# Splitting the first-row scaling by convolution group and moving the first tokens of row 1 to the Vector engine

A Trainium2 kernel in raw Bass, reviewed for correctness before it was run.

## The reference

~~~python
import numpy as np
import jax
import jax.numpy as jnp
def _softmax(x, axis=-1):
    return jax.nn.softmax(x, axis=axis)
def _gelu(x):
    return jax.nn.gelu(x, approximate=True)
def _silu(x):
    return jax.nn.silu(x)
def _sigmoid(x):
    return jax.nn.sigmoid(x)
def _layernorm(x, axis=-1, eps=1e-05):
    m = jnp.mean(x, axis=axis, keepdims=True)
    v = jnp.var(x, axis=axis, keepdims=True)
    return (x - m) / jnp.sqrt(v + eps)
def _scatter_add(tgt, idx, src, axis=0):
    return tgt.at[idx].add(src)
def _segment_sum(src, seg, n):
    return jax.ops.segment_sum(src, seg, n)
kernel_name = 'mk_vit_tower_cls_d1_tok_img512_r4_086c2f'
def setup_inputs(seed: int=0):
    np.random.seed(seed)
    _w = jnp.asarray
    def _rec_inputs():
        import jax
        import jax.numpy as jnp
        _rk = jax.random.key(seed)
        x = -0.000190493 + 0.999948 * jax.random.normal(jax.random.fold_in(_rk, 1), (64, 2, 104, 104), jnp.float32)
        cls_tok = 0.02 * jax.random.normal(jax.random.fold_in(_rk, 5), (1, 1, 128), jnp.float32)
        return (x, cls_tok)
    x, cls_tok = _rec_inputs()
    def _L0_tok_setup():
        import jax, jax.numpy as jnp
        import numpy as np
        HP = 4
        PATCH = 8
        EPS = 1e-07
        def _shifts(x):
            h, w = (x.shape[2], x.shape[3])
            pad2 = ((0, 0), (0, 0))
            left_up = jnp.pad(x[:, :, HP:, :w - HP], pad2 + ((0, HP), (HP, 0)))
            right_up = jnp.pad(x[:, :, HP:, HP:], pad2 + ((0, HP), (0, HP)))
            left_down = jnp.pad(x[:, :, :h - HP, :w - HP], pad2 + ((HP, 0), (HP, 0)))
            right_down = jnp.pad(x[:, :, :h - HP, HP:], pad2 + ((HP, 0), (0, HP)))
            return (left_up, right_up, left_down, right_down)
        key = jax.random.key(seed)
        k1, k2, k3, k4 = jax.random.split(key, 4)
        B, C, S = (128, 2, 104)
        embed_dim = 128
        x = jax.random.normal(k1, (B, C, S, S), dtype=jnp.float32)
        gamma = 1.0 + 0.05 * jax.random.normal(k2, (10, S, S), dtype=jnp.float32)
        beta = 0.05 * jax.random.normal(k3, (10, S, S), dtype=jnp.float32)
        W = 0.02 * jax.random.normal(k4, (embed_dim, 10, PATCH, PATCH), dtype=jnp.float32)
        b = jnp.zeros((embed_dim,), dtype=jnp.float32)
        return {'x': x, 'gamma': gamma, 'beta': beta, 'W': W, 'b': b}
    _L0_tok_all = _L0_tok_setup()
    _L0_tok_in = {k: v for k, v in _L0_tok_all.items() if k in ('gamma', 'beta', 'W', 'b')}
    del _L0_tok_all
    def _L0_attn_setup():
        import jax, jax.numpy as jnp
        import numpy as np
        from jax import lax
        B, T, D = (16, 1024, 128)
        LR = 0.01
        key = jax.random.key(seed)
        k1, k2, k3, k4 = jax.random.split(key, 4)
        scale = 1.0 / jnp.sqrt(jnp.float32(D))
        return {'x': jax.random.normal(k1, (B, T, D), dtype=jnp.float32), 'Wq': jax.random.normal(k2, (D, D), dtype=jnp.float32) * scale, 'Wk': jax.random.normal(k3, (D, D), dtype=jnp.float32) * scale, 'Wv': jax.random.normal(k4, (D, D), dtype=jnp.float32) * scale, 'memory0': jnp.zeros((D, D), dtype=jnp.float32)}
    _L0_attn_all = _L0_attn_setup()
    _L0_attn_in = {k: v for k, v in _L0_attn_all.items() if k in ('Wq', 'Wk', 'Wv', 'memory0')}
    del _L0_attn_all
    def _L0_ffn_setup():
        import jax, jax.numpy as jnp
        import numpy as np
        MARK_AX = 0
        OP_MUL = 1
        OPCODE_BASE = 2
        ALU_LO, ALU_HI = (64, 80)
        AX_CARRY_LO, AX_CARRY_HI = (96, 112)
        OUTPUT_LO, OUTPUT_HI = (128, 144)
        NIB_A, NIB_B, RESULT, OP_START = (0, 1, 2, 3)
        GE_DIM = 160
        N_POS = 8
        N_LAYERS = 7
        OPCODE = 27
        def _decode_nibble(x16):
            return jnp.argmax(x16 > 0.5, axis=-1).astype(x16.dtype)
        key = jax.random.key(seed)
        k1, k2, k3 = jax.random.split(key, 3)
        x_bd = jax.random.uniform(k1, (4, 2048, 128), dtype=jnp.float32)
        W = jax.random.normal(k2, (N_LAYERS, GE_DIM, GE_DIM), dtype=jnp.float32) * 0.05
        b = jax.random.normal(k3, (N_LAYERS, GE_DIM), dtype=jnp.float32) * 0.01
        return {'x_bd': x_bd, 'W': W, 'b': b}
    _L0_ffn_all = _L0_ffn_setup()
    _L0_ffn_in = {k: v for k, v in _L0_ffn_all.items() if k in ('W', 'b')}
    del _L0_ffn_all
    return {'x': x, 'cls_tok': cls_tok, 'L0_tok_gamma': _L0_tok_in['gamma'], 'L0_tok_beta': _L0_tok_in['beta'], 'L0_tok_W': _L0_tok_in['W'], 'L0_tok_b': _L0_tok_in['b'], 'L0_attn_Wq': _L0_attn_in['Wq'], 'L0_attn_Wk': _L0_attn_in['Wk'], 'L0_attn_Wv': _L0_attn_in['Wv'], 'L0_attn_memory0': _L0_attn_in['memory0'], 'L0_ffn_W': _L0_ffn_in['W'], 'L0_ffn_b': _L0_ffn_in['b']}
def reference(x, cls_tok, L0_tok_gamma, L0_tok_beta, L0_tok_W, L0_tok_b, L0_attn_Wq, L0_attn_Wk, L0_attn_Wv, L0_attn_memory0, L0_ffn_W, L0_ffn_b):
    import jax
    import jax.numpy as jnp
    def _L0_tok_ref(x, gamma, beta, W, b):
        import jax, jax.numpy as jnp
        import numpy as np
        HP = 4
        PATCH = 8
        EPS = 1e-07
        def _shifts(x):
            h, w = (x.shape[2], x.shape[3])
            pad2 = ((0, 0), (0, 0))
            left_up = jnp.pad(x[:, :, HP:, :w - HP], pad2 + ((0, HP), (HP, 0)))
            right_up = jnp.pad(x[:, :, HP:, HP:], pad2 + ((0, HP), (0, HP)))
            left_down = jnp.pad(x[:, :, :h - HP, :w - HP], pad2 + ((HP, 0), (HP, 0)))
            right_down = jnp.pad(x[:, :, :h - HP, HP:], pad2 + ((HP, 0), (0, HP)))
            return (left_up, right_up, left_down, right_down)
        lu, ru, ld, rd = _shifts(x)
        concat = jnp.concatenate((x, lu, ru, ld, rd), axis=1)
        mean = jnp.mean(concat, axis=(1, 2, 3), keepdims=True)
        var = jnp.var(concat, axis=(1, 2, 3), keepdims=True)
        normed = (concat - mean) * jax.lax.rsqrt(var + EPS)
        normed = normed * gamma[None] + beta[None]
        y = jax.lax.conv_general_dilated(normed, W, window_strides=(PATCH, PATCH), padding='VALID', dimension_numbers=('NCHW', 'OIHW', 'NCHW'))
        y = y + b[None, :, None, None]
        B, E = (y.shape[0], y.shape[1])
        y = y.reshape(B, E, -1).transpose(0, 2, 1)
        return y
    def _L0_attn_ref(x, Wq, Wk, Wv, memory0):
        import jax, jax.numpy as jnp
        import numpy as np
        from jax import lax
        B, T, D = (16, 1024, 128)
        LR = 0.01
        q = jnp.einsum('btd,ed->bte', x, Wq)
        k = jnp.einsum('btd,ed->bte', x, Wk)
        v = jnp.einsum('btd,ed->bte', x, Wv)
        qT = jnp.swapaxes(q, 0, 1)
        kT = jnp.swapaxes(k, 0, 1)
        vT = jnp.swapaxes(v, 0, 1)
        def step(S, qkv):
            qt, kt, vt = qkv
            S = S + LR * jnp.einsum('bd,be->de', vt, kt)
            out = jnp.einsum('de,be->bd', S, qt)
            return (S, out)
        _, outs = lax.scan(step, memory0, (qT, kT, vT))
        return jnp.swapaxes(outs, 0, 1)
    def _L0_ffn_ref(x_bd, W, b):
        import jax, jax.numpy as jnp
        import numpy as np
        MARK_AX = 0
        OP_MUL = 1
        OPCODE_BASE = 2
        ALU_LO, ALU_HI = (64, 80)
        AX_CARRY_LO, AX_CARRY_HI = (96, 112)
        OUTPUT_LO, OUTPUT_HI = (128, 144)
        NIB_A, NIB_B, RESULT, OP_START = (0, 1, 2, 3)
        GE_DIM = 160
        N_POS = 8
        N_LAYERS = 7
        OPCODE = 27
        def _decode_nibble(x16):
            return jnp.argmax(x16 > 0.5, axis=-1).astype(x16.dtype)
        B, S, D = x_bd.shape
        mask = (x_bd[..., MARK_AX] >= 0.5) & (x_bd[..., OP_MUL] >= 0.5)
        a_lo = _decode_nibble(x_bd[..., ALU_LO:ALU_LO + 16])
        a_hi = _decode_nibble(x_bd[..., ALU_HI:ALU_HI + 16])
        b_lo = _decode_nibble(x_bd[..., AX_CARRY_LO:AX_CARRY_LO + 16])
        b_hi = _decode_nibble(x_bd[..., AX_CARRY_HI:AX_CARRY_HI + 16])
        op_val = x_bd[..., OPCODE_BASE + OPCODE]
        x_ge = jnp.zeros((B, S, N_POS, GE_DIM), dtype=x_bd.dtype)
        x_ge = x_ge.at[..., 0, NIB_A].set(a_lo)
        x_ge = x_ge.at[..., 1, NIB_A].set(a_hi)
        x_ge = x_ge.at[..., 0, NIB_B].set(b_lo)
        x_ge = x_ge.at[..., 1, NIB_B].set(b_hi)
        x_ge = x_ge.at[..., :, OP_START + OPCODE].set(op_val[..., None])
        h = x_ge
        for i in range(N_LAYERS):
            h = jnp.einsum('bspd,ed->bspe', h, W[i]) + b[i]
            if i < N_LAYERS - 1:
                h = jax.nn.relu(h)
        res_lo = jnp.clip(jnp.round(h[..., 0, RESULT]), 0, 15).astype(jnp.int32)
        res_hi = jnp.clip(jnp.round(h[..., 1, RESULT]), 0, 15).astype(jnp.int32)
        m = mask[..., None].astype(x_bd.dtype)
        add_lo = 2.0 * jax.nn.one_hot(res_lo, 16, dtype=x_bd.dtype) * m
        add_hi = 2.0 * jax.nn.one_hot(res_hi, 16, dtype=x_bd.dtype) * m
        out = x_bd.at[..., OUTPUT_LO:OUTPUT_LO + 16].add(add_lo)
        out = out.at[..., OUTPUT_HI:OUTPUT_HI + 16].add(add_hi)
        return out
    h = _L0_tok_ref(x, L0_tok_gamma, L0_tok_beta, L0_tok_W, L0_tok_b)
    h = jnp.concatenate([jnp.broadcast_to(cls_tok, (h.shape[0], 1, h.shape[2])), h], axis=1)
    h = h + _L0_attn_ref(_layernorm(h, axis=-1), L0_attn_Wq, L0_attn_Wk, L0_attn_Wv, L0_attn_memory0)
    h = h + _L0_ffn_ref(_layernorm(h, axis=-1), L0_ffn_W, L0_ffn_b)
    return h
_drawn_inputs = setup_inputs
def setup_inputs(seed=0):
    import zlib
    import numpy as np
    out = dict(_drawn_inputs(seed))
    spreads = {'L0_tok_b': (0.0, 0.1), 'L0_attn_memory0': (0.0, 0.527)}
    factors = {}
    for name, (base, spread) in spreads.items():
        noise = np.random.default_rng([zlib.crc32(name.encode()), seed]).standard_normal(out[name].shape)
        drawn = base * np.exp(spread * noise) if base else spread * noise
        out[name] = jnp.asarray(drawn.astype(out[name].dtype))
    for name, factor in factors.items():
        out[name] = (out[name] * factor).astype(out[name].dtype)
    return out
~~~

## The kernel before

This version passed the check below.

Parts that the change does not touch are left out, as marked.

~~~python
from contextlib import ExitStack
import concourse.bass as bass
from concourse import mybir
F32 = mybir.dt.float32
F32R = mybir.dt.float32r
ALU = mybir.AluOpType
ACT = mybir.ActivationFunctionType
AX = mybir.AxisListType
P = 128
B = 64
E = 128
S = 104
HALF = 4
N = S // (2 * HALF)
PATCHES = N * N
SHIFTS = 5
LR = 0.01
LN_EPS = 1e-5
TOK_EPS = 1e-7
PIXELS = 2 * SHIFTS * S * S
TILES = (PATCHES + 1) // 2
PER_GROUP = 4
GROUPS = (TILES + PER_GROUP - 1) // PER_GROUP
TOKENS = 2 * PER_GROUP
COLS = TOKENS * B
EARLY = 5
LEAD = 2
START = -LEAD * PER_GROUP
CONV_END = 71
ROW_SLOTS = 4
ROW = (N + N + 1) * B
RING = 2 * N
G_SLOTS = 10
VALUE_SLOTS = 8
STATE_SLOTS = 8
H_SLOTS = 5
H2_SLOTS = 6
OUT_SLOTS = 6
PRODUCTS = 3
TERM_ROWS = PRODUCTS * TOKENS * 2
STAT_CHUNKS = [(0, 16), (16, 16), (32, 20), (52, 16), (68, 16), (84, 12), (96, 8)]
STATS = [(0, 4, "mid", 3), (100, 4, "mid", 3), (0, 4, "edge", 2), (100, 4, "edge", 2),
         (4, 48, "edge", 3), (52, 44, "edge", 3), (96, 4, "edge", 3)] + [(4 * q, 4, "mid", 5) for q in range(1, 25) if q not in (21, 22, 23)]
SCALAR_PART, SCALAR_ROWS = 5, (84, 12)
WQ, WK, WV, MEM, IDENT, SAME = range(6)
def tokens_of(g):
    return range(TOKENS * g, min(TOKENS * g + TOKENS, PATCHES))
def tiles_of(g):
    return range(PER_GROUP * g, min(PER_GROUP * g + PER_GROUP, TILES))
TOP, BOTTOM = 3, 1
LAST_ROW = N * (N - 1)
def pieces(g, s):
    a, z = tokens_of(g)[0], tokens_of(g)[-1] + 1
    if s == TOP + 1:
        a = max(a, N)
    if s == BOTTOM + 1:
        z = min(z, LAST_ROW)
    if a >= z:
        return []
    cuts, out = [a, z], []
    cuts[1:1] = [t for t in range(a + 1, z) if t % RING == 0 or (s == TOP and t == N)]
    for a, z in zip(cuts, cuts[1:]):
        mid = a + (z - a + 1) // 2 if z - a > 4 else z
# ... lines 64 to 67 left out
LATE_ITEMS = [item for g in range(EARLY, GROUPS) for item in conv_items(g)]
LATE_COST = [n for _, _, _, n in LATE_ITEMS]
FIRST = (2, 2, 1, 1, 1, 1, 1, 1)
# ... lines 71 to 74 left out
ITEM_STEPS = [late_item_step(i) for i in range(len(LATE_ITEMS))]
GROUP_STEP = {g: max(st for (gi, _, _, _), st in zip(LATE_ITEMS, ITEM_STEPS) if gi == g) for g in range(EARLY, GROUPS)}
def last_group_of_row(r):
    return (N * r + N - 1) // TOKENS
TAIL = PER_GROUP * (GROUPS - 4)
BACK = 4
def sum_step(t):
    return t - t % PER_GROUP + 1 + t % PER_GROUP // 2
def add_step(g):
    return PER_GROUP * g + 2 * PER_GROUP - 1
def affine_step(g):
    return add_step(g) + 1 + PER_GROUP
def finish_step(t):
    return affine_step(t // PER_GROUP) + 1 + t % PER_GROUP
LAST = GROUPS - 2
LAST_TILES = range(PER_GROUP * LAST, TILES)
EARLY_ROWS = 4
BY_SCALAR = ((2, 4), (3, 4), (4, 3))
BY_VECTOR = ((4, 4),)
ROW_4_TOKENS = {-7: (0, 5), -6: (5, 4), -4: (9, 4)}
EARLY_TOKENS = TOKENS * EARLY
CORNER = 3 * N
def pool_scales(r, s):
    return SHIFTS * (r - 1) + s + 1 - len([at for at in BY_SCALAR + BY_VECTOR if at <= (r, s)])
FIRST_SCALES = (-7, -5, -4, -3, -2)
def scale_step(r, s):
    if r == EARLY_ROWS:
        return FIRST_SCALES[s]
    g = last_group_of_row(r - 2)
    steps = [st for (gi, si, _, _), st in zip(LATE_ITEMS, ITEM_STEPS) if gi == g and si == s]
    return 1 + max(steps)
LATE_SCALES = [(r, s, scale_step(r, s)) for r in range(EARLY_ROWS, N) for s in range(SHIFTS)
               if (r, s) not in BY_SCALAR + BY_VECTOR + ((N - 1, BOTTOM + 1),)]
def tower(nc, x_rows, x_windows, first_offsets, first_gamma, gamma, beta, weight, top_weight, last_row, smalls, bias, owners, cls_tok,
          out, parked):
    with ExitStack() as ctx:
        def sb(name, shape, dtype=F32):
            return ctx.enter_context(nc.sbuf_tensor(name, shape, dtype))
        def pb(name):
            return ctx.enter_context(nc.psum_tensor(name, [P, 512], F32))
        def sem(name):
            return ctx.enter_context(nc.semaphore(name))
        images = sb("images", [P, S, S])
        rows = sb("rows", [P, ROW_SLOTS, 2 * N + 1, B])
        gam = sb("gam", [P, SHIFTS, PATCHES])
        gam_first = sb("gam_first", [P, SHIFTS, N])
        bet = sb("bet", [P, SHIFTS, PATCHES])
        wt = sb("wt", [P, SHIFTS, E])
        top_wt = sb("top_wt", [P, E])
        bottom = sb("bottom", [P, E + N])
        small = sb("small", [P, 6, E])
        own = sb("own", [P, TOKENS])
        bias_col = sb("bias_col", [P, 1])
        columns = sb("columns", [P, 2, PATCHES])
        picks = sb("picks", [EARLY_TOKENS, EARLY, 2, 2, TERM_ROWS], F32R)
        scaled = sb("scaled", [P, SHIFTS, RING, B])
        g_t = sb("g_t", [P, G_SLOTS, COLS])
        g_high = sb("g_high", [P, 2, COLS], F32R)
# ... lines 133 to 192 left out
        cls_in = sem("cls_in")
        gamma_in = sem("gamma_in")
        first_gamma_in = sem("first_gamma_in")
        first_right_in = sem("first_right_in")
# ... lines 197 to 200 left out
        first_offsets_in = sem("first_offsets_in")
        row_in = [sem(f"row_in{i}") for i in range(ROW_SLOTS)]
        images_in = [sem(f"images_in{i}") for i in range(len(STAT_CHUNKS))]
        terms_parked = sem("terms_parked")
# ... lines 205 to 216 left out
        w_high_ready = sem("w_high_ready")
        w_low_ready = sem("w_low_ready")
        cls_t_ready = sem("cls_t_ready")
        columns_done = sem("columns_done")
        columns_ready = sem("columns_ready")
        tables_done = sem("tables_done")
        table_high_ready = sem("table_high_ready")
        table_low_ready = sem("table_low_ready")
        terms_zero = sem("terms_zero")
        stats_step = sem("stats_step")
        sums_ready = sem("sums_ready")
        scalar_sums_ready = sem("scalar_sums_ready")
        image_sums_done = sem("image_sums_done")
        image_var_ready = sem("image_var_ready")
        image_power_ready = sem("image_power_ready")
        scale_parts_step = sem("scale_parts_step")
        scale_cols_zero = sem("scale_cols_zero")
        scale_cols_ready = sem("scale_cols_ready")
        scale_rows_done = sem("scale_rows_done")
        own_scales_ready = sem("own_scales_ready")
        scaled_first = sem("scaled_first")
        scaled_rows = sem("scaled_rows")
        scaled_by_scalar = sem("scaled_by_scalar")
        scaled_by_vector = sem("scaled_by_vector")
        corner_scaled = sem("corner_scaled")
        owners_in = sem("owners_in")
        owners_zero = sem("owners_zero")
        picks_ready = sem("picks_ready")
        picked = sem("picked")
        early_rows_ready = sem("early_rows_ready")
        conv_step = sem("conv_step")
        group_done = sem("group_done")
        g_ready = sem("g_ready")
        early_terms = sem("early_terms")
        g_whole = sem("g_whole")
        high_ready = sem("high_ready")
        low_ready = sem("low_ready")
        turned = sem("turned")
        h_ready = sem("h_ready")
        ln1_stats_ready = sem("ln1_stats_ready")
        ln1_mv_ready = sem("ln1_mv_ready")
        ln1_var_ready = sem("ln1_var_ready")
        rho_ready = sem("rho_ready")
# ... lines 260 to 292 left out
        def vr_bank(t):
            if t in (1, 3):
                return second_ps
            if t in LAST_TILES[2:]:
                return second_ps if t % 2 else first_ps
            return conv_ps[1] if t >= TAIL + PER_GROUP and t % 2 == 0 else vr_ps
        def rho_of(t):
            return last_rstd[:, t - LAST_TILES[0]:t - LAST_TILES[0] + 1] if t in LAST_TILES else rstd[
# ... lines 301 to 307 left out
        def ln2_part(buf, g):
            return buf[:, g + BACK, PER_GROUP:PER_GROUP + len(ln2_tiles(g)) + (g == 0)]
        def banks_of(t):
            g = t // PER_GROUP
            if g == LAST - 1:
                return turn_ps, conv_ps[0]
            if g == LAST:
                return conv_ps[1], vr_ps
            return (second_ps, None) if g > LAST else (first_ps, second_ps)
        def ln2_col(t):
            return t if t < PER_GROUP else t + 1
        def ln2_cols(g):
            return ln2_col(ln2_tiles(g)[0]), ln2_col(ln2_tiles(g)[-1]) + (2 if g == 0 else 1)
        def last_cols(part):
            return (ln2_col(LAST_TILES[0]), ln2_col(LAST_TILES[3])) if part == 0 else (ln2_col(LAST_TILES[3]), ln2_col(TILES - 1) + 1)
        def last_part(buf, part):
            at = PER_GROUP + 3 * part
            return buf[:, LAST + BACK, at:at + 3 - part]
        def wait_scaled(eng, s, a, n):
            last = (a + n - 1) // N
            if a // N == 0:
                eng.wait_ge(scaled_first, s + 1)
            if a + n - 1 == CORNER:
                eng.wait_ge(corner_scaled, s + 1)
                last -= 1
            if (last, s) in BY_SCALAR:
                eng.wait_ge(scaled_by_scalar, BY_SCALAR.index((last, s)) + 1)
            elif (last, s) in BY_VECTOR:
                eng.wait_ge(scaled_by_vector, 1)
            elif last > 0:
                eng.wait_ge(scaled_rows, pool_scales(last, s))
        def wait_group(eng, g):
            if g < EARLY:
                eng.wait_ge(g_whole, g + 1)
            else:
                eng.wait_ge(g_ready, g + 1)
        def tile_of(buf, slots, t):
            at = (t % PER_GROUP) * E
            return buf[t // PER_GROUP % slots][:, at:at + E]
        def scale_shift(eng, r, s):
            offsets = (r if s < 3 else r - 1) % ROW_SLOTS
            right = N + (s - 1) % 2
            window = rows[:, r % ROW_SLOTS, 0:N] if s == 0 else rows[:, offsets, right:right + N]
            skip = 1 if r * N == CORNER else 0
            gains = gam_first[:, s] if r == 0 else gam[:, s, r * N + skip:r * N + N]
            if (r, s) == (N - 1, BOTTOM):
                gains = bottom[:, E:E + N]
            at = r % 2 * N
            return eng.tensor_tensor(scaled[:, s, at + skip:at + N], window[:, skip:N],
                                     gains.unsqueeze(2).to_broadcast([P, N - skip, B]), ALU.mult)
        block = ctx.enter_context(nc.Block())
        @block.sync
        def _(sp):
            def load_row(r):
                if r >= ROW_SLOTS:
                    sp.wait_ge(scaled_rows, pool_scales(r - 3, SHIFTS - 1))
                    sp.wait_ge(scaled_by_scalar, len([at for at in BY_SCALAR if at[0] <= r - 3]))
                    if r - 3 >= EARLY_ROWS:
                        sp.wait_ge(scaled_by_vector, 1)
                    if r - 3 >= CORNER // N:
                        sp.wait_ge(corner_scaled, SHIFTS)
                sp.dma_start(rows[:, r % ROW_SLOTS], x_windows[:, r]).then_inc(row_in[r % ROW_SLOTS], 16)
            def load_images(i):
                row, count = STAT_CHUNKS[i]
                sp.dma_start(images[:, row:row + count], x_rows[:, row:row + count]).then_inc(images_in[i], 16)
            def store(g):
                sp.wait_ge(result_ready, g + 1)
                if g in (LAST - 2, LAST - 1):
                    sp.wait_ge(pool_finished, g - LAST + 3)
                count = len(tiles_of(g))
                block_of = result[g % OUT_SLOTS].rearrange("p (k e) -> p k e", e=E)
                for half in range(2):
                    sp.dma_start(out[:, bass.ds(1 + TOKENS * g + half, count, 2)],
                                 block_of[half * B:half * B + B, 0:count]).then_inc(stored[g % OUT_SLOTS], 16)
            sp.dma_start(gam_first[:], first_gamma).then_inc(first_gamma_in, 16)
            sp.dma_start(rows[:, 0, 0:N], x_windows[:, 0, 0:N]).then_inc(row_in[0], 16)
            sp.dma_start(wt[:], weight).then_inc(weight_in, 16)
            sp.dma_start(rows[:, 0, N:2 * N + 1], x_windows[:, 0, N:2 * N + 1]).then_inc(first_right_in, 16)
            sp.dma_start(rows[:, ROW_SLOTS - 1, N:2 * N], first_offsets).then_inc(first_offsets_in, 16)
            sp.dma_start(top_wt[:], top_weight).then_inc(top_in, 16)
            sp.dma_start(gam[:], gamma).then_inc(gamma_in, 16)
            sp.dma_start(bet[:], beta).then_inc(beta_in, 16)
            load_row(1)
            sp.dma_start(small[:], smalls).then_inc(small_in, 16)
            load_images(0)
            load_images(1)
            load_row(2)
            load_images(2)
            load_images(3)
            load_images(4)
            load_images(5)
            load_images(6)
            sp.wait_ge(scaled_first, TOP + 1)
            load_row(3)
            load_row(4)
            for blk in range(2):
                count = P if blk == 0 else PATCHES - P
                sp.wait_ge(table_low_ready, blk + 1)
                sp.dma_start(parked[blk * P:blk * P + count], term_parts[0:count, blk].bitcast(F32)).then_inc(terms_parked, 16)
            sp.wait_ge(terms_zero, 1)
            sp.wait_ge(terms_parked, 32)
            full = PATCHES // TOKENS
            for prod, part in enumerate((0, 1, 0)):
                at, src = prod * 2 * TOKENS, parked[EARLY_TOKENS:full * TOKENS, :, part].rearrange("(g j) k e -> (j k) g e", j=TOKENS)
                sp.dma_start(terms[at:at + 2 * TOKENS, EARLY:full].bitcast(F32), src).then_inc(terms_in, 16)
                sp.dma_start(terms[at:at + 2, full].bitcast(F32), parked[full * TOKENS, :, part]).then_inc(terms_in, 16)
            next_row = 5
            for t in range(START, TAIL):
                if t == 0:
                    sp.dma_start(bottom[:], last_row).then_inc(bottom_in, 16)
                while next_row < N and (next_row - 3 < EARLY_ROWS or scale_step(next_row - 3, SHIFTS - 1) < t):
                    load_row(next_row)
                    next_row += 1
                for g in range(GROUPS):
# ... lines 422 to 426 left out
            for g in range(GROUPS):
                if finish_step(PER_GROUP * g + PER_GROUP - 1) + 1 >= TAIL and g < LAST:
                    store(g)
            sp.wait_ge(result_ready, LAST + 2)
            sp.wait_ge(last_three_ready, 1)
            at = (H_SLOTS + H2_SLOTS + LAST % OUT_SLOTS) * width
            sp.dma_start(out[:, bass.ds(1 + TOKENS * LAST, PER_GROUP + 1, 2)],
                         spare[0:B, at:at + (PER_GROUP + 1) * E].rearrange("p (k e) -> p k e", e=E)).then_inc(last_stored, 16)
            for i in range(OUT_SLOTS):
# ... lines 436 to 439 left out
        def _(pe):
            def conv(item):
                g, s, a, n = item
                if s == 0 and a == tokens_of(g)[0] and g >= 2:
                    pe.wait_ge(g_ready, g - 1)
                wait_scaled(pe, s, a, n)
                at, first = (a - tokens_of(g)[0]) * B, s == 0 and a == tokens_of(g)[0]
                held = wt[:, s]
                if s == TOP and a < N:
                    pe.wait_ge(top_in, 16)
                    held = top_wt[:]
                if s == BOTTOM and a >= LAST_ROW:
                    pe.wait_ge(bottom_in, 16)
                    held = bottom[:, 0:E]
                last = pe.matmul(conv_ps[g % 2][:, at:at + n * B], held, scaled[:, s, a % RING:a % RING + n],
                                 start=first, stop=(g < EARLY and s >= TOP and (s == SHIFTS - 1 or a < N)), skip_group_check=True)
                if a + n == tokens_of(g)[-1] + 1:
                    last.then_inc(conv_step, 2 if (g, s) == (0, TOP) else 1)
                    if s == SHIFTS - 1 and g >= EARLY:
                        pe.wait_ge(terms_in, 16 * 2 * PRODUCTS)
                        cols = len(tokens_of(g)) * B
# ... lines 461 to 495 left out
            def products(g):
                tiles = tiles_of(g)
                pe.wait_ge(vr_ready, tile_no(tiles[-1]))
                for t in tiles:
                    at, slot = (t % PER_GROUP) * E, t % VALUE_SLOTS
                    first_bank, second_bank = banks_of(t)
                    first = pe.matmul(first_bank[:, at:at + E], values[0:B, slot, 0], values[0:B, slot, 1], start=True,
                                      stop=True, skip_group_check=True)
                    if t < TILES - 1:
                        second = pe.matmul(second_bank[:, at:at + E], values[B:P, slot, 0], values[B:P, slot, 1], start=True,
                                           stop=True, skip_group_check=True)
                first.then_inc(first_done, len(tiles))
                if tiles[-1] < TILES - 1:
                    second.then_inc(second_done, len(tiles))
# ... lines 510 to 519 left out
            def step(t):
                g, i = t // PER_GROUP, t % PER_GROUP
                if t == START:
                    late_conv(t, 0)
                if i == 0 and g + LEAD < GROUPS:
                    turn(g + LEAD)
                if t > START:
# ... lines 527 to 533 left out
                late_conv(t, 1)
                if i == 0 and g >= 0:
                    if g > 0:
                        pe.wait_ge(state_ready, states_to(t - 1))
# ... lines 538 to 569 left out
            conv_shifts(0, 0, SHIFTS)
            pe.wait_ge(gamma_in, 16)
            pe.wait_ge(beta_in, 16)
            for kind, table in enumerate((bet, gam)):
# ... lines 574 to 632 left out
        def _(act):
# ... lines 634 to 651 left out
            def scale_part(r, s, j):
                act.wait_ge(row_in[r % ROW_SLOTS], 16 * (r // ROW_SLOTS + 1))
                act.wait_ge(gamma_in, 16)
                act.wait_ge(conv_step, SHIFTS * last_group_of_row(r - 2) + s + 1)
                return scale_token(r * N + j, s)
# ... lines 657 to 760 left out
            act.wait_ge(zeros_ready, 1)
            act.copy(terms[:], zeros[:].unsqueeze(1).to_broadcast([P, GROUPS, E])).then_inc(terms_zero, 1)
            act.wait_ge(cls_in, 32)
            act.wait_ge(cls_padded, 1)
            act.copy(cls_t[:, B:P], cls_col[:].to_broadcast([P, B])).then_inc(cls_t_ready, 1)
            act.wait_ge(small_in, 16)
            act.wait_ge(ones_ready, 1)
# ... lines 768 to 808 left out
            act.mul(scalar_sums[:, 1:2], scalar_sums[:, 1:2], float(SHIFTS)).then_inc(scalar_sums_ready, 1)
            act.wait_ge(row_in[CORNER // N], 16)
            for s in range(SHIFTS):
                act.wait_ge(conv_step, SHIFTS * last_group_of_row(0) + s + 1)
                scale_token(CORNER, s).then_inc(corner_scaled, 1)
            group_out(3)
            act.wait_ge(image_power_ready, 1)
            act.copy(scale_cols[:, 0:TERM_ROWS].rearrange("p (r k) -> p r k", k=2),
                     moments[:, 5:7].unsqueeze(1).to_broadcast([P, TERM_ROWS // 2, 2])).then_inc(scale_cols_ready, 1)
            scale_here(3, 4)
            group_out(4)
# ... lines 820 to 823 left out
        def _(dve):
# ... lines 825 to 854 left out
            def ln1_variance(tiles, to):
                a, z = tiles[0] + 1, tiles[-1] + 2
                dve.wait_ge(ln1_mv_ready, min(tiles[0] // PER_GROUP, LAST) + 2)
                dve.tensor_scalar(to, ln1_mv[:, a:z, 1], powers[:, 10:11], moments[:, 3:4], ALU.add,
                                  ALU.mult).then_inc(ln1_var_ready, 1)
            def add_out(t):
                g, at, a = t // PER_GROUP, (t % PER_GROUP) * E, P if t < TILES - 1 else B
# ... lines 862 to 865 left out
                dve.scalar_tensor_tensor(tile_of(h2, H2_SLOTS, t)[0:a], bank[0:a, at:at + E], rho_of(t)[0:a],
                                         tile_of(h, H_SLOTS, t)[0:a], ALU.mult, ALU.add).then_inc(h2_ready, 1)
            def ln2_stats_of(t):
                if TAIL <= t < LAST_TILES[0]:
# ... lines 870 to 876 left out
            def add_cls():
                dve.wait_ge(out_done, 1)
                dve.scalar_tensor_tensor(cls_h2[B:P], out_ps[B:P, 0:E], cls_rho[B:P], cls_h[B:P], ALU.mult,
                                         ALU.add).then_inc(h2_ready, 1)
            def cls_stats():
# ... lines 882 to 897 left out
            def ln2_affine(g, part=0):
# ... lines 899 to 902 left out
                else:
                    dve.wait_ge(ln2_rstd_ready, g - (LAST - BACK) + 1 + part)
                dve.scalar_tensor_tensor(ln2_gain[:, a:z], unit[:, 0:z - a], 1.0, roots, ALU.mult, ALU.add)
                dve.scalar_tensor_tensor(ln2_shift[:, a:z], ln2_mv[:, a:z, 0], -1.0, roots, ALU.mult,
                                         ALU.mult).then_inc(ln2_affine_ready, 1)
            def step(t):
                g, i = t // PER_GROUP, t % PER_GROUP
# ... lines 910 to 933 left out
                for k in range(GROUPS):
                    if add_step(k) == t - 1:
                        ln2_moments(k)
                        ln2_variance(k)
                if i == 2 and ahead < GROUPS:
                    ln1_moments(tiles_of(ahead))
                    ln1_variance(tiles_of(ahead), var[:, ahead, 0:PER_GROUP])
                if t in (START + 1, START + 2):
                    whole(t - START + 2)
                if t == -2:
                    for r, s in BY_VECTOR:
                        dve.wait_ge(row_in[r % ROW_SLOTS], 16 * (r // ROW_SLOTS + 1))
                        dve.wait_ge(gamma_in, 16)
                        dve.wait_ge(conv_step, SHIFTS * last_group_of_row(r - 2) + s + 1)
                        scale_shift(dve, r, s).then_inc(scaled_by_vector, 1)
                for k in range(GROUPS):
                    if affine_step(k) == t:
# ... lines 951 to 1028 left out
                finish_here(LAST_TILES[3]).then_inc(last_three_ready, 1)
            dve.memset(zeros[:], 0.0).then_inc(zeros_ready, 1)
            dve.memset(cls_t[:], 0.0).then_inc(cls_padded, 1)
            dve.memset(cls_h[0:B], 0.0)
            dve.memset(cls_h2[0:B], 0.0)
            dve.memset(scale_cols[:], 0.0).then_inc(scale_cols_zero, 1)
            dve.memset(var[:], 1.0)
            dve.memset(unit, 1.0)
            dve.memset(own[:], 0.0).then_inc(owners_zero, 1)
            dve.memset(powers[:, 10:11], LN_EPS)
            dve.memset(powers[:, 11:12], -1.0 / E).then_inc(ones_ready, 1)
            dve.wait_ge(zeros_ready, 1)
            dve.tensor_copy(picks[:].rearrange("p g k a r -> p (g k a) r"), zeros[0:EARLY_TOKENS, 0:TERM_ROWS].unsqueeze(
                1).to_broadcast([EARLY_TOKENS, 4 * EARLY, TERM_ROWS])).then_inc(picks_ready, 1)
            dve.wait_ge(first_gamma_in, 16)
            dve.wait_ge(row_in[0], 16)
            for s in range(TOP + 1):
                if s == 1:
                    dve.wait_ge(first_right_in, 16)
                if s == TOP:
                    dve.wait_ge(first_offsets_in, 16)
                scale_shift(dve, 0, s).then_inc(scaled_first, 1)
            dve.wait_ge(small_in, 16)
            for i, w in enumerate((WQ, WK)):
                dve.bn_stats(w_stats[:, i], small[:, w]).then_inc(weight_stats_done, 1)
            dve.wait_ge(weight_stats_done, 2)
            for i in range(2):
                dve.bn_aggr(w_mv[:, i], w_stats[:, i]).then_inc(weight_means_ready, 1)
            dve.wait_ge(weight_means_ready, 2)
            dve.tensor_scalar(w_minus[:], w_mv[:, :, 0], -1.0, None, ALU.mult).then_inc(weight_means_ready, 1)
            dve.wait_ge(cls_in, 32)
            dve.bn_stats(ln1_stats[:, 0], cls_h[:]).then_inc(ln1_stats_ready, 1)
            dve.wait_ge(ln1_stats_ready, 1)
            dve.bn_aggr(ln1_mv[:, 0], ln1_stats[:, 0]).then_inc(ln1_mv_ready, 1)
            dve.wait_ge(ln1_mv_ready, 1)
            dve.tensor_scalar(cls_var[:], ln1_mv[:, 0, 1:2], LN_EPS, None, ALU.add).then_inc(ln1_var_ready, 1)
            dve.wait_ge(picks_ready, 1)
            for kind in range(2):
                for prod, part in enumerate((0, 1, 0)):
                    at = prod * 2 * TOKENS + kind
                    last = dve.tensor_copy(picks[:, :, kind, part, at:at + 2 * TOKENS - 1:2],
                                           small[0:EARLY_TOKENS, IDENT, 0:EARLY_TOKENS].rearrange("p (g j) -> p g j", j=TOKENS))
            last.then_inc(picks_ready, 1)
            for i, (row, count) in enumerate(STAT_CHUNKS):
                dve.wait_ge(images_in[i], 16)
                for j, (first, n, cols, _) in enumerate(STATS):
                    if row <= first + n - 1 < row + count:
                        part = images[:, first:first + n]
                        if cols == "mid":
                            part = part[:, :, HALF:S - HALF]
# ... lines 1079 to 1081 left out
                if i == 1:
                    dve.wait_ge(w_high_ready, 1)
                    dve.tensor_tensor(w_low[:, 0:E], out_ps[:, 0:E], w_high[:, 0:E], ALU.subtract)
                    dve.scalar_tensor_tensor(w_low[:, E:2 * E], out_ps[:, E:2 * E], LR, w_high[:, E:2 * E], ALU.mult,
                                             ALU.subtract).then_inc(w_low_ready, 1)
                    for blk, ps in enumerate((turn_ps, second_ps)):
# ... lines 1088 to 1093 left out
            dve.wait_ge(consts_ready, 2)
            dve.tensor_tensor(stat_tmp[:, 0], stats[:, :, 1], stat_w[:, 0], ALU.mult)
            dve.tensor_tensor(weighted, stats[:, :, 2], stat_w[:, 1], ALU.mult).then_inc(stats_step, 1)
            dve.wait_ge(stats_step, 2)
            dve.tensor_reduce(sums[:, 0:1], stat_tmp[:, 0], AX.X, ALU.add).then_inc(sums_ready, 1)
            dve.tensor_tensor(stat_tmp[:, 1], stats[:, :, 1], stat_tmp[:, 0], ALU.mult).then_inc(stats_step, 1)
            dve.wait_ge(stats_step, 3)
            dve.tensor_tensor(stat_tmp[:, 0], weighted, stat_tmp[:, 1], ALU.add).then_inc(stats_step, 1)
# ... lines 1102 to 1104 left out
            dve.wait_ge(image_sums_done, 1)
            dve.tensor_scalar(moments[:, 0:1], both[:, 0:1], 1.0 / PIXELS ** 2, None, ALU.mult).then_inc(stats_step, 1)
            dve.tensor_scalar(moments[:, 6:7], both[:, 0:1], -1.0 / PIXELS, None, ALU.mult).then_inc(stats_step, 1)
            dve.wait_ge(stats_step, 5)
            dve.tensor_scalar(moments[:, 2:3], both[:, 0:1], moments[:, 0:1], TOK_EPS, ALU.mult,
                              ALU.subtract).then_inc(stats_step, 1)
            dve.wait_ge(stats_step, 7)
            dve.scalar_tensor_tensor(moments[:, 3:4], both[:, 1:2], 1.0 / PIXELS, moments[:, 2:3], ALU.mult,
                                     ALU.subtract).then_inc(image_var_ready, 1)
            scale_rows = out_ps[:, 0:B]
            a, z = 4 * TOKENS, TERM_ROWS
            dve.wait_ge(scale_rows_done, 1)
            dve.tensor_copy(row_high[:], scale_rows).then_inc(scale_parts_step, 1)
            dve.wait_ge(scale_parts_step, 1)
            dve.tensor_tensor(scale_rows[a:z], scale_rows[a:z], row_high[a:z], ALU.subtract).then_inc(scale_parts_step, 1)
            dve.wait_ge(scale_parts_step, 2)
            dve.tensor_tensor(own_scales[:].rearrange("p (j b) -> p j b", b=B),
                              scale_rows.unsqueeze(1).to_broadcast([P, TOKENS, B]),
                              own[:].unsqueeze(2).to_broadcast([P, TOKENS, B]),
                              ALU.mult).then_inc(own_scales_ready, 1)
            whole(0)
            whole(1)
            whole(2)
            for t in range(START, TAIL):
                step(t)
            tail()
        @block.gpsimd
        def _(pool):
            def scale(r, s):
                if s == 0:
                    pool.wait_ge(row_in[r % ROW_SLOTS], 16 * (r // ROW_SLOTS + 1))
                if r >= 2:
                    pool.wait_ge(conv_step, SHIFTS * last_group_of_row(r - 2) + s + 1)
                if (r, s) == (N - 1, BOTTOM):
                    pool.wait_ge(bottom_in, 16)
                scale_shift(pool, r, s).then_inc(scaled_rows, 2 if (r, s) == (N - 1, BOTTOM) else 1)
            def low(g):
                pool.wait_ge(high_ready, g + 1)
                pool.tensor_tensor(low_of(g), g_t[:, g % G_SLOTS, 0:len(tiles_of(g)) * E], high_of(g),
                                   ALU.subtract).then_inc(low_ready, 1)
            def power(g):
                back, cols = g - BACK, PER_GROUP
                pool.wait_ge(ln1_var_ready, g + 2)
                if back >= 0:
                    pool.wait_ge(ln2_var_ready, back + 1)
                    cols = 2 * PER_GROUP + (back == 0)
                pool.tensor_tensor(rstd[:, g, 0:cols], var[:, g, 0:cols], powers[:, 0:cols], ALU.pow).then_inc(rho_ready, 1)
            def add_outs(g):
                pool.wait_ge(out_scaled, tiles_of(g)[-1] - TAIL + 1)
                pool.tensor_tensor(h2[g % H2_SLOTS], h2[g % H2_SLOTS], h[g % H_SLOTS], ALU.add).then_inc(pool_h2_ready, 1)
            def finish_here(t):
                g = t // PER_GROUP
                pool.wait_ge(ln2_affine_ready, g + 1)
                pool.wait_ge(stored[g % OUT_SLOTS], 32 * (g // OUT_SLOTS))
                return pool.tensor_scalar(tile_of(result, OUT_SLOTS, t), tile_of(h2, H2_SLOTS, t), gain_of(t), shift_of(t),
                                          ALU.mult, ALU.add)
            def ln2_power(g):
                pool.wait_ge(ln2_var_ready, g + 1)
# ... lines 1163 to 1168 left out
            def step(t):
                g, i = t // PER_GROUP, t % PER_GROUP
                if i == 0 and g + LEAD < GROUPS:
                    low(g + LEAD)
                if i == 3 and g + LEAD < GROUPS:
                    power(g + LEAD)
                for r, s, st in LATE_SCALES:
# ... lines 1176 to 1200 left out
            last.then_inc(consts_ready, 1)
            pool.wait_ge(gamma_in, 16)
            for r in range(1, EARLY_ROWS):
                for s in range(SHIFTS):
                    if r == 2 and s == 0:
                        pool.wait_ge(consts_ready, 2)
                        pool.wait_ge(ln1_var_ready, 1)
                        pool.tensor_tensor(cls_rho[:], cls_var[:], powers[:, 0:1], ALU.pow).then_inc(rho_ready, 1)
                    if r == EARLY_ROWS - 1 and s == 1:
                        pool.wait_ge(image_var_ready, 1)
                        pool.tensor_tensor(moments[:, 4:6], moments[:, 3:4].to_broadcast([P, 2]), powers[:, 8:10],
                                           ALU.pow).then_inc(image_power_ready, 1)
                    if (r, s) not in BY_SCALAR:
# ... lines 1214 to 1217 left out
def kernel(x, cls_tok, L0_tok_gamma, L0_tok_beta, L0_tok_W, L0_tok_b, L0_attn_Wq, L0_attn_Wk, L0_attn_Wv,
# ... lines 1219 to 1236 left out
    first_offsets[0:B] = offsets[B:P, 0, 1:N + 1]
    gains = windows(gamma.reshape(SHIFTS, 2, S, S))
    first_gains = gains[:, :, 0].copy()
    first_gains[0:B, TOP] = gains[B:P, TOP + 1, 0]
    weight = w.reshape(E, SHIFTS, 2, 2, HALF, 2, HALF).transpose(3, 5, 2, 4, 6, 1, 0).reshape(P, SHIFTS, E)
    last_row = np.concatenate([np.concatenate([weight[0:B, s], gains[0:B, s, N - 1]], axis=1)
                               for s in (BOTTOM, BOTTOM + 1)])
    smalls = np.zeros((P, 6, E), np.float32)
    smalls[:, WQ], smalls[:, WK] = np.asarray(L0_attn_Wq), np.asarray(L0_attn_Wk)
# ... lines 1246 to 1248 left out
    arrays = {
# ... lines 1250 to 1252 left out
        "first_gamma": first_gains,
        "gamma": gains.reshape(P, SHIFTS, PATCHES),
        "beta": windows(beta.reshape(SHIFTS, 2, S, S)).reshape(P, SHIFTS, PATCHES),
        "weight": weight,
        "top_weight": np.concatenate([weight[B:P, TOP + 1], weight[B:P, TOP]]),
        "last_row": last_row,
        "smalls": smalls,
        "bias": np.asarray(L0_tok_b).reshape(E),
        "owners": np.tile(np.repeat(np.eye(TOKENS, dtype=np.float32), 2, axis=0), (PRODUCTS, 1)),
# ... lines 1262 to 1265 left out
    for name, a in arrays.items():
        in_map[name] = np.ascontiguousarray(a)
        args.append(nc.dram_tensor(name, in_map[name].shape, F32, kind="ExternalInput").ap())
    args.append(nc.dram_tensor("out", (B, PATCHES + 1, E), F32, kind="ExternalOutput").ap())
    args.append(nc.dram_tensor("parked", (PATCHES, 2, 2, E), F32, kind="Internal").ap())
# ... lines 1271 to 1273 left out
~~~

## The change

The change lets the first two convolution groups start sooner. Row 0 is scaled in two passes, the eight tokens of group 0 first and then the five left. The Vector engine then scales tokens 13 to 15 of row 1, which complete group 1, and counts them on a new semaphore `scaled_second`. The Pool engine keeps tokens 16 to 25 of row 1, and row 1 is loaded ahead of `beta`.

~~~diff
--- before.py
+++ after.py
@@ -93,8 +93,9 @@
 BY_VECTOR = ((4, 4),)
 ROW_4_TOKENS = {-7: (0, 5), -6: (5, 4), -4: (9, 4)}
 EARLY_TOKENS = TOKENS * EARLY
 CORNER = 3 * N
+SECOND = 2 * TOKENS
 def pool_scales(r, s):
     return SHIFTS * (r - 1) + s + 1 - len([at for at in BY_SCALAR + BY_VECTOR if at <= (r, s)])
 FIRST_SCALES = (-7, -5, -4, -3, -2)
 def scale_step(r, s):
@@ -234,8 +235,9 @@
         scale_cols_ready = sem("scale_cols_ready")
         scale_rows_done = sem("scale_rows_done")
         own_scales_ready = sem("own_scales_ready")
         scaled_first = sem("scaled_first")
+        scaled_second = sem("scaled_second")
         scaled_rows = sem("scaled_rows")
         scaled_by_scalar = sem("scaled_by_scalar")
         scaled_by_vector = sem("scaled_by_vector")
         corner_scaled = sem("corner_scaled")
@@ -325,16 +327,18 @@
             return buf[:, LAST + BACK, at:at + 3 - part]
         def wait_scaled(eng, s, a, n):
             last = (a + n - 1) // N
             if a // N == 0:
-                eng.wait_ge(scaled_first, s + 1)
+                eng.wait_ge(scaled_first, s + 1 if a < TOKENS else TOP + 1 + s + 1)
             if a + n - 1 == CORNER:
                 eng.wait_ge(corner_scaled, s + 1)
                 last -= 1
             if (last, s) in BY_SCALAR:
                 eng.wait_ge(scaled_by_scalar, BY_SCALAR.index((last, s)) + 1)
             elif (last, s) in BY_VECTOR:
                 eng.wait_ge(scaled_by_vector, 1)
+            elif 0 < last and a + n <= SECOND:
+                eng.wait_ge(scaled_second, s + 1)
             elif last > 0:
                 eng.wait_ge(scaled_rows, pool_scales(last, s))
         def wait_group(eng, g):
             if g < EARLY:
@@ -343,19 +347,19 @@
                 eng.wait_ge(g_ready, g + 1)
         def tile_of(buf, slots, t):
             at = (t % PER_GROUP) * E
             return buf[t // PER_GROUP % slots][:, at:at + E]
-        def scale_shift(eng, r, s):
+        def scale_shift(eng, r, s, first=0, stop=N):
             offsets = (r if s < 3 else r - 1) % ROW_SLOTS
             right = N + (s - 1) % 2
             window = rows[:, r % ROW_SLOTS, 0:N] if s == 0 else rows[:, offsets, right:right + N]
-            skip = 1 if r * N == CORNER else 0
-            gains = gam_first[:, s] if r == 0 else gam[:, s, r * N + skip:r * N + N]
+            skip = 1 if r * N == CORNER else first
+            gains = gam_first[:, s, skip:stop] if r == 0 else gam[:, s, r * N + skip:r * N + stop]
             if (r, s) == (N - 1, BOTTOM):
                 gains = bottom[:, E:E + N]
             at = r % 2 * N
-            return eng.tensor_tensor(scaled[:, s, at + skip:at + N], window[:, skip:N],
-                                     gains.unsqueeze(2).to_broadcast([P, N - skip, B]), ALU.mult)
+            return eng.tensor_tensor(scaled[:, s, at + skip:at + stop], window[:, skip:stop],
+                                     gains.unsqueeze(2).to_broadcast([P, stop - skip, B]), ALU.mult)
         block = ctx.enter_context(nc.Block())
         @block.sync
         def _(sp):
             def load_row(r):
@@ -385,10 +389,10 @@
             sp.dma_start(rows[:, 0, N:2 * N + 1], x_windows[:, 0, N:2 * N + 1]).then_inc(first_right_in, 16)
             sp.dma_start(rows[:, ROW_SLOTS - 1, N:2 * N], first_offsets).then_inc(first_offsets_in, 16)
             sp.dma_start(top_wt[:], top_weight).then_inc(top_in, 16)
             sp.dma_start(gam[:], gamma).then_inc(gamma_in, 16)
+            load_row(1)
             sp.dma_start(bet[:], beta).then_inc(beta_in, 16)
-            load_row(1)
             sp.dma_start(small[:], smalls).then_inc(small_in, 16)
             load_images(0)
             load_images(1)
             load_row(2)
@@ -396,9 +400,9 @@
             load_images(3)
             load_images(4)
             load_images(5)
             load_images(6)
-            sp.wait_ge(scaled_first, TOP + 1)
+            sp.wait_ge(scaled_first, 2 * (TOP + 1))
             load_row(3)
             load_row(4)
             for blk in range(2):
                 count = P if blk == 0 else PATCHES - P
@@ -1046,9 +1050,15 @@
                 if s == 1:
                     dve.wait_ge(first_right_in, 16)
                 if s == TOP:
                     dve.wait_ge(first_offsets_in, 16)
-                scale_shift(dve, 0, s).then_inc(scaled_first, 1)
+                scale_shift(dve, 0, s, 0, TOKENS).then_inc(scaled_first, 1)
+            for s in range(TOP + 1):
+                scale_shift(dve, 0, s, TOKENS).then_inc(scaled_first, 1)
+            dve.wait_ge(gamma_in, 16)
+            dve.wait_ge(row_in[1], 16)
+            for s in range(SHIFTS):
+                scale_shift(dve, 1, s, 0, SECOND - N).then_inc(scaled_second, 1)
             dve.wait_ge(small_in, 16)
             for i, w in enumerate((WQ, WK)):
                 dve.bn_stats(w_stats[:, i], small[:, w]).then_inc(weight_stats_done, 1)
             dve.wait_ge(weight_stats_done, 2)
@@ -1136,9 +1146,9 @@
                 if r >= 2:
                     pool.wait_ge(conv_step, SHIFTS * last_group_of_row(r - 2) + s + 1)
                 if (r, s) == (N - 1, BOTTOM):
                     pool.wait_ge(bottom_in, 16)
-                scale_shift(pool, r, s).then_inc(scaled_rows, 2 if (r, s) == (N - 1, BOTTOM) else 1)
+                scale_shift(pool, r, s, SECOND - N if r == 1 else 0).then_inc(scaled_rows, 2 if (r, s) == (N - 1, BOTTOM) else 1)
             def low(g):
                 pool.wait_ge(high_ready, g + 1)
                 pool.tensor_tensor(low_of(g), g_t[:, g % G_SLOTS, 0:len(tiles_of(g)) * E], high_of(g),
                                    ALU.subtract).then_inc(low_ready, 1)
~~~

## The check

The check is the build for the chip, then a run in the instruction-level simulator with its race detector on. The run must end, and the outputs must be finite and agree with the reference within bounds. The ways it can end:

A. it passes
B. a data race: two accesses to the same memory (SBUF, PSUM or DRAM) that nothing orders, a PSUM bank conflict among them
C. a semaphore race: a wait that different increments can meet, or an increment or clear that is not ordered with a wait and can change what the wait sees
D. deadlock or hang: instructions wait on each other for ever, whether the build finds the cycle, the simulator stops, or the run times out
E. NaN or inf turns up in an output or on the way
F. wrong values: finite, but they differ from the reference by more than the check allows
G. a read of memory that was never written or still holds another tile's data, or an access out of bounds
H. the build refuses the kernel: no space, an operand or instruction that the hardware rules do not allow, or a check of the builder such as low-precision accumulation
I. the chip stops the program with an error

## The review, before the run

The constants are N = 13, TOKENS = 8, SECOND = 16, RING = 26, ROW_SLOTS = 4. Several lines are left out, so only visible waits are argued from.

**Shapes.** For r = 0 the slices are 0:8 and 8:13 of the window, `gam_first` and the output. For r = 1 the Vector engine takes ring entries 13:16 with `gam[:, s, 13:16]`. Pool takes 16:26 with `gam[:, s, 16:26]`. The two writes are disjoint and together cover the row. Row 3 keeps `skip = 1`, and the bottom case keeps all 13 columns. Safe.

**`scaled_first`.** The Vector engine makes eight increments, 1 to 4 for tokens 0–7 and 5 to 8 for tokens 8–12. Group 0 waits for `s + 1`. Pieces starting in 8..12 wait for `TOP + 1 + s + 1`, which is 5 to 8. Shift 4 has no row 0 piece. Safe.

**`scaled_second`.** Group 1 ends at token 15, so every group 1 piece reaching row 1 has `a + n == 16` and waits for `s + 1`. Group 2 starts at 16 and waits for `scaled_rows`, with `pool_scales(1, s) = s + 1`. No piece straddles 16. Safe.

**Ring reuse in `scaled`.** Row 2 by Pool, the corner by ScalarE and row 3 by Pool all wait for a `conv_step` of group 1 or later. That convolution waited for the Vector writes. Safe.

**Progress.** The new Vector waits are on `gamma_in` and `row_in[1]`. Sync issues both loads before its first wait, so there is no cycle. One more semaphore should fit.

**Reuse of the `rows` slots.** This deserves the least trust. `scale_shift` takes `offsets = (r if s < 3 else r - 1) % ROW_SLOTS`. For r = 1 and s = 3 or 4 the Vector engine therefore reads slot 0:
- s = 3 reads `rows[:, 0, 13:16]`.
- s = 4 reads `rows[:, 0, 14:17]`.

Row 4 also belongs in slot 0, so `load_row(4)` overwrites those bytes with a DMA into `rows[:, 0]`. Before it, Sync has waited only for these:
- `sp.wait_ge(scaled_first, 2 * (TOP + 1))`, which covers all Vector work on row 0.
- `sp.wait_ge(scaled_rows, pool_scales(r - 3, SHIFTS - 1))`, which is 5, Pool's share of row 1.
- `scaled_by_scalar` at 0, which is empty.

In the old version those five Pool increments meant that every reader of row 0's offsets was done. Now two readers sit on the Vector engine and are counted only in `scaled_second`, which Sync never waits for. They come after the eighth `scaled_first` increment in Vector order, so that wait does not cover them.

Nothing visible gives a transitive order either. Pool's row 1 waits for `row_in[1]` and `gamma_in`, and the `conv_step` wait begins at `r >= 2`. The two Vector reads and the row 4 DMA write are unordered. Five 192-element Vector operations will probably finish before Pool's five 640-element ones, so the values may come out right. A detector that follows semaphores still sees a read against an unordered write.

`load_row(3)` replaces slot 3, read only for row 0's shift 3, and `scaled_first` at 8 covers that. `load_row(5)` replaces slot 1. It waits for row 2, whose scaling waited for group 1's convolution and so for `scaled_second`. Only `load_row(4)` is exposed. A wait for `scaled_second` at SHIFTS before it would close the gap.

**Numerics.** The products are the same, made by another engine. No new uninitialised read is visible, because `first_right_in` is waited for before the slot 0 offsets are read.

Chances: A 14%, B 77%, C 2%, D 2%, E 0.5%, F 2%, G 1%, H 1%, I 0.5%.

Forecast: B

## The result

The version failed with a data race.

~~~text
RaceCondition: Single-core race (core 0)
WRITE(rows) without proper synchronization with prior op READ(rows) which is DVE instruction #23, but this WRITE is only synchronized with DVE instructions through #19. The current op is SDMA packets on HWDGE queue of SP (qSPDynamicHW) engines 0,1,2,3,4,5,6,7,8,9,10,11,12,13,14,15 (#19 on engine 0).
Prior Instruction I-2700 : DVE TensorTensor out=[dt.float32@scaled_set+5824:[[8320, 128], [1, 192]]] in=[dt.float32@rows_set+832:[[6912, 128], [1, 192]], dt.float32@gam_set+520:[[845, 128], [1, 3], [0, 64]]] op=AluOpType.mult  update:S[scaled_second]++1
Current Instruction I-74 :  SP DMACopy wait:S[scaled_by_scalar]>=0 out=[dt.float32@rows_set:[[6912, 128], [1, 1728]]] in=[dt.float32@x_windows_set+6912:[[22464, 128], [1, 1728]]] queue=qSPDynamicHW mode=Copy oob_is_err=True cce_op=AluOpType.bypass single_packet=False ant_dge_precooked=True  update:S[row_in0]+=16
~~~

## The repair

A later version passed the same check. Against the failing version:

~~~diff
--- before.py
+++ after.py
@@ -364,18 +364,20 @@
         def _(sp):
             def load_row(r):
                 if r >= ROW_SLOTS:
                     sp.wait_ge(scaled_rows, pool_scales(r - 3, SHIFTS - 1))
                     sp.wait_ge(scaled_by_scalar, len([at for at in BY_SCALAR if at[0] <= r - 3]))
                     if r - 3 >= EARLY_ROWS:
                         sp.wait_ge(scaled_by_vector, 1)
                     if r - 3 >= CORNER // N:
                         sp.wait_ge(corner_scaled, SHIFTS)
+                if r == ROW_SLOTS:
+                    sp.wait_ge(scaled_second, SHIFTS)
                 sp.dma_start(rows[:, r % ROW_SLOTS], x_windows[:, r]).then_inc(row_in[r % ROW_SLOTS], 16)
             def load_images(i):
                 row, count = STAT_CHUNKS[i]
                 sp.dma_start(images[:, row:row + count], x_rows[:, row:row + count]).then_inc(images_in[i], 16)
             def store(g):
                 sp.wait_ge(result_ready, g + 1)
                 if g in (LAST - 2, LAST - 1):
                     sp.wait_ge(pool_finished, g - LAST + 3)
                 count = len(tiles_of(g))
~~~

## Why

**The fault.** The change hands part of row 1's scaling to the Vector engine: `scale_shift(dve, 1, s, 0, SECOND - N).then_inc(scaled_second, 1)`. Inside `scale_shift`, `offsets = (r if s < 3 else r - 1) % ROW_SLOTS`. For r = 1 and s = 3 or 4 the window therefore comes from slot 0, the slot of row 0. `load_row(4)` overwrites that slot, since 4 % 4 = 0, and Sync issues it without waiting for the new readers.

**Reading the message.**
- The prior operation reads `rows` from element 832 = 13 × 64, for 192 = 3 × 64 elements. A slot holds 27 × 64 = 1728 elements, so this is slot 0, columns 13 to 15.
- It writes `scaled` at 5824 = 3 × 26 × 64 + 13 × 64, and takes gains from 520 = 3 × 169 + 13. Both give s = 3 and token 13. It updates `scaled_second`.
- The current operation reads `x_windows` from 6912 = 4 × 1728, which is row 4. It fills the first 1728 elements of `rows`, the whole of slot 0. The printed wait `scaled_by_scalar>=0` is the empty count, because no `BY_SCALAR` entry has row 1 or less.

**Why the order reaches only #19.** Counting Vector instructions from the first `memset`, there are ten memsets, one copy into `picks`, and eight row 0 scales, which are #12 to #19. Row 1's five scales follow as #20 to #24, so s = 3 is #23, as printed. The eighth `scaled_first` increment is on #19, and Sync's `sp.wait_ge(scaled_first, 2 * (TOP + 1))` orders the DMA exactly that far.

The other wait, `scaled_rows` at `pool_scales(1, 4)` = 5, counts Pool's tokens 16 to 25 only. Before the change those five increments covered the whole of row 1, shifts 3 and 4 included. After it they no longer cover tokens 13 to 15. In the lines shown, Pool's row 1 does not wait for the Vector engine, so no indirect order arises either.

**The second reader.** The scale for s = 4, which is #24 by the same count, reads slot 0, columns 14 to 16. It lies under the same write and is equally unordered. The message names only #23.

**The repair.** It adds `if r == ROW_SLOTS: sp.wait_ge(scaled_second, SHIFTS)` before the DMA. ROW_SLOTS is 4, so it acts for row 4 only. The value 5 is reached only when all five Vector scales of row 1 have completed, so the DMA is behind both slot 0 readers. A wait for 4 would still leave s = 4 open.

This cures the fault: it orders the write after the reads instead of hiding them from the checker. It adds no cycle in the lines shown. Those scales wait for `gamma_in` and `row_in[1]`, whose loads Sync issues earlier. The later version passed. The printed repair contains nothing else.

Slot 1, which the other three Vector scales of row 1 read, is replaced by `load_row(5)`. That load comes after the repaired wait in Sync's program. In the failing version it was already behind row 2's scaling, which waited for group 1's convolution and so for `scaled_second`.

**What is not settled.** The run shows a missing order. It does not show the DMA arriving before a read, nor any wrong output.

## On a chip

The missing order is real on a chip: engines synchronize only through semaphores (the Trainium skill, Trainium Architecture — The Big Picture), so row 4's data could land in slot 0 before the Vector engine reads it, giving finite but wrong products for tokens 13 to 15 in shifts 3 and 4. The code makes that timing look unlikely, because Sync first waits for Pool's five larger scales of row 1. No chip run is shown.

## The review in hindsight

The review forecast B and named the pair the tool reported. The deciding step was to evaluate `offsets` for r = 1 and s = 3 or 4 and find slot 0. It then asked which count Sync checks before `load_row(4)`: "Now two readers sit on the Vector engine and are counted only in `scaled_second`, which Sync never waits for." It also saw that these reads follow the eighth `scaled_first` increment, which is the #19 limit in the message. The fix it proposed, `scaled_second` at SHIFTS, is the one applied.

One sentence is loose: "In the old version those five Pool increments meant that every reader of row 0's offsets was done." Row 0's own shifts 1 and 2 also read slot 0's offsets, on the Vector engine. In the old version they were covered by `sp.wait_ge(scaled_first, TOP + 1)`, not by Pool's increments. The review does give the new form of that wait its role in the first bullet above the sentence, so the conclusion stands.

## What to carry to other kernels

When part of a job moves to another engine with its own semaphore, list every wait on the old semaphore and ask which accesses it used to stand for. Consumers of the result are easy to update; the wait that frees an input buffer for its next load may need the new count as well. Work out the slot each moved instruction reads, since one trip may read the slot of a neighbouring row, and make the waits reach the last of those readers on each engine.
